# Graph propagation, layer normalisation and a top-two mixture of experts

A Trainium2 kernel in raw Bass, and a series of changes to it. Each change is traced through the code, then its result is given.

`build_setup` prepares the matrix scale factors and the normalised features and leaves arrays in DRAM scratch. `build_graph` walks 32 units, u = B * c + b, where c is one of four 512-column chunks and b one of eight batch entries. Sync loads the operands, vector scales the matrix, scalar and gpsimd split matrix and features into FP32R high and low parts, and tensor sums three products per block into one of two PSUM banks before projection, normalisation and routing. `build_experts` then runs E experts per unit with the `up_product` ahead of the `down_product` by LAG steps and R = 4 rotating buffers. Handovers between queues are ordered by counting semaphores, most of which count units, halves, quarters of a matrix chunk or experts; those of a DMA rise by 16.

## The inputs

The reference program's inputs, by name, type and shape:

~~~text
x: float32 [8, 2048, 128]
adj: float32 [2048, 2048]
L0_gnn_W: float32 [128, 128]
L0_ffn_router_w: float32 [8, 128]
L0_ffn_w1: float32 [8, 128, 128]
L0_ffn_b1: float32 [8, 128]
L0_ffn_w2: float32 [8, 128, 128]
L0_ffn_b2: float32 [8, 128]
~~~

## The kernel

This version passes the check below. Parts that the changes do not touch are left out, as marked.

~~~python
import concourse.bass as bass
from concourse import mybir
from contextlib import ExitStack
FP32 = mybir.dt.float32
FP32R = mybir.dt.float32r
U32 = mybir.dt.uint32
ALU = mybir.AluOpType
ACT = mybir.ActivationFunctionType
AX = mybir.AxisListType
P = 128
class Plan:
    pass
def gnn_moe_kernel(nc, x, adj, gnn_w, router_w, w1, b1, w2, b2, out):
    B, N, D = x.shape
    E = router_w.shape[0]
    MB = N // P
    CW = 512
    NC = N // CW
    Q = CW // P
    U = NC * B
    PAIRS = B // 2
    v = Plan()
# ... lines 23 to 26 left out
    v.s_dram = nc.dram_tensor("s_scratch", (NC, P, MB, CW), FP32, kind="Internal").ap()
    v.xn_dram = nc.dram_tensor("xn_scratch", (B, P, MB, D), FP32, kind="Internal").ap()
    v.z_dram = nc.dram_tensor("z_scratch", (U, P, 2, CW), FP32, kind="Internal").ap()
    v.c_dram = nc.dram_tensor("c_scratch", (U, 2 * E, CW), FP32, kind="Internal").ap()
    v.res_dram = nc.dram_tensor("res_scratch", (U, P, CW), FP32, kind="Internal").ap()
    ctx = ExitStack()
    with ctx:
        limit = nc.sbuf_usable_end
        cursor = [nc.sbuf_base]
        def sb(name, shape, dt, at=None):
            c = cursor if at is None else at
            size = 4
            for n in shape[1:]:
                size *= n
            c[0] = (c[0] + 63) // 64 * 64
            t = nc.alloc_sbuf_tensor_at(name, shape, dt, offset=c[0])
            c[0] += size
            return t
        def sem(name):
            return ctx.enter_context(nc.semaphore(name))
        v.banks = [ctx.enter_context(nc.psum_tensor(f"bank{i}", [P, 512], FP32)) for i in range(8)]
# ... lines 48 to 53 left out
        v.b1_sb = sb("b1_sb", [P, E], FP32)
        v.d_row = sb("d_row", [P, N], FP32)
        v.d_col = sb("d_col", [P, 2 * MB], FP32)
        base = cursor[0]
        at = [base]
        v.low = [sb(f"low{i}", [P, N], FP32, at) for i in range(3)]
        v.up = [sb(f"up{i}", [P, MB - 1, P], FP32, at) for i in range(3)]
        v.total = [sb(f"total{i}", [P, CW], FP32, at) for i in range(4)]
        v.s_low = [sb(f"s_low{i}", [P, N], FP32, at) for i in range(2)]
        v.s_up = [sb(f"s_up{i}", [P, MB - 1, P], FP32, at) for i in range(2)]
        v.deg_low = sb("deg_low", [P, MB, NC], FP32, at)
        v.deg_up = sb("deg_up", [P, MB, MB], FP32, at)
        v.deg_parts = sb("deg_parts", [P, 2, MB], FP32, at)
        v.deg = sb("deg", [P, MB], FP32, at)
        v.deg_pos = sb("deg_pos", [P, MB], FP32, at)
        v.deg_safe = sb("deg_safe", [P, MB], FP32, at)
        v.deg_root = sb("deg_root", [P, MB], FP32, at)
        v.d_inv = sb("d_inv", [P, MB], FP32, at)
        v.diag_d = sb("diag_d", [P, Q, P], FP32, at)
        v.x_in = [sb(f"x_in{i}", [P, MB, P], FP32, at) for i in range(2)]
        v.xn_out = [sb(f"xn_out{i}", [P, MB, P], FP32, at) for i in range(2)]
        v.stats0 = sb("stats0", [P, MB, 6], FP32, at)
        v.mv0 = [sb(f"mv0{i}", [P, MB, 2], FP32, at) for i in range(2)]
        v.var_eps0 = sb("var_eps0", [P, MB], FP32, at)
        v.rstd0 = sb("rstd0", [P, MB], FP32, at)
        assert at[0] <= limit, at
        at = [base]
        v.l_hi = [sb(f"l_hi{i}", [P, MB, CW], FP32R, at) for i in range(2)]
        v.l_lo = [sb(f"l_lo{i}", [P, MB, CW], FP32R, at) for i in range(2)]
        v.s_st = sb("s_st", [P, Q, CW], FP32, at)
        v.xn_in = [sb(f"xn_in{i}", [P, MB // 2, P], FP32, at) for i in range(2)]
        v.x_hi = [sb(f"x_hi{i}", [P, MB // 2, P], FP32R, at) for i in range(2)]
        v.x_lo = [sb(f"x_lo{i}", [P, MB // 2, P], FP32R, at) for i in range(2)]
        v.x_res = sb("x_res", [P, Q, P], FP32, at)
        v.y_t = sb("y_t", [P, CW], FP32, at)
        v.x1 = sb("x1", [P, Q, P], FP32, at)
        v.z = sb("z", [P, Q, P], FP32, at)
        v.res = sb("res", [P, Q, P], FP32, at)
        v.z_t = sb("z_t", [P, CW], FP32, at)
        v.z_hl = sb("z_hl", [P, 2, CW], FP32R, at)
        v.stats = sb("stats", [P, Q, 6], FP32, at)
        v.mv = sb("mv", [P, Q, 2], FP32, at)
        v.var_eps = sb("var_eps", [P, Q], FP32, at)
        v.rstd = sb("rstd", [P, Q], FP32, at)
        v.logits = sb("logits", [P, Q, E], FP32, at)
        v.top_val = sb("top_val", [P, Q, 8], FP32, at)
        v.top_idx = sb("top_idx", [P, Q, 8], U32, at)
        v.top_idx_f = sb("top_idx_f", [P, Q, 2], FP32, at)
        v.shifted = sb("shifted", [P, Q, E], FP32, at)
        v.expo = sb("expo", [P, Q, E], FP32, at)
        v.is_1st = sb("is_1st", [P, Q, E], FP32, at)
        v.is_2nd = sb("is_2nd", [P, Q, E], FP32, at)
        v.is_top = sb("is_top", [P, Q, E], FP32, at)
        v.picked = sb("picked", [P, Q, E], FP32, at)
        v.sum_all = sb("sum_all", [P, Q], FP32, at)
        v.sum_top = sb("sum_top", [P, Q], FP32, at)
        v.guarded = sb("guarded", [P, Q], FP32, at)
        v.inv_top = sb("inv_top", [P, Q], FP32, at)
        v.gate = sb("gate", [P, Q, E], FP32, at)
        v.gate_hl = sb("gate_hl", [P, Q, 2 * E], FP32, at)
        v.gate_t = sb("gate_t", [2 * E, CW], FP32, at)
        assert at[0] <= limit, at
        at = [base]
        v.w_raw = sb("w_raw", [P, 2, E, P], FP32, at)
# ... lines 118 to 130 left out
        R = v.R = 4
# ... lines 132 to 141 left out
def build_setup(nc, sem, v):
    B, N, D, E, MB, CW, NC, Q = v.B, v.N, v.D, v.E, v.MB, v.CW, v.NC, v.Q
# ... lines 144 to 167 left out
    def groups(k):
        out = [("low", k, g, Q * g, min(Q, k + 1 - Q * g)) for g in range(k // Q + 1)]
        out += [("up", k, g, Q * g, min(Q, k - Q * g)) for g in range((k + Q - 1) // Q)]
        return out
# ... lines 172 to 174 left out
    LNB = 4
    with nc.Block() as block:
# ... lines 177 to 198 left out
        @block.gpsimd
        def _(pool):
            pool.memset(ident[:, :], 0.0).then_inc(consts_made, 1)
            pool.memset(ones[:, :], 1.0).then_inc(consts_made, 1)
            pool.memset(v.neg_half[:, :], -0.5).then_inc(consts_made, 1)
            for e in range(E):
                pool.memset(v.iota_e[:, :, e:e + 1], float(e)).then_inc(consts_made, 1)
            pool.wait_ge(consts_made, 3 + E)
            pool.affine_select(out=ident[:, :], in_=ident[:, :], compare_op=ALU.not_equal, fill=1.0,
                               base=0, pattern=[[-1, P]], channel_multiplier=1).then_inc(consts_made, 1)
            pool.wait_ge(deg_ready, 6)
            pool.tensor_tensor(out=v.deg_root[:, :], in0=v.deg_safe[:, :], in1=v.neg_half[:, :],
                               op=ALU.pow).then_inc(root_ready, 1)
            with pool.Fori(0, B) as b:
                pool.wait_ge(ln_var, b + 1)
                pool.tensor_tensor(out=v.rstd0[:, :], in0=v.var_eps0[:, :], in1=v.neg_half[:, :],
                                   op=ALU.pow).then_inc(ln_rstd, 1)
        @block.scalar
        def _(act):
# ... lines 218 to 248 left out
            for c in range(NC):
                act.wait_ge(d_spread, c + 1)
                act.activation(v.d_row[:, c * CW:(c + 1) * CW], v.banks[4 + c % 2][:, :], ACT.Copy).then_inc(d_row_ready, 1)
            for s in range(2):
                act.wait_ge(low_out[s], 16 * sum(1 + (kk % Q != Q - 1 and kk >= Q) for kk in range(s, MB, 2)))
# ... lines 254 to 278 left out
        def _(dve):
# ... lines 280 to 311 left out
            dve.wait_ge(deg_ready, 7)
            for half in range(2):
                dve.tensor_scalar(v.d_col[:, half * MB:(half + 1) * MB], v.d_inv[:, :], -0.5, None, ALU.mult).then_inc(deg_ready, 1)
            for c in range(NC):
                if c:
# ... lines 317 to 320 left out
            def normalise(h, s):
# ... lines 322 to 332 left out
                for m in range(MB):
                    last = dve.tensor_scalar(v.xn_out[s][:, m, :], v.x_in[s][:, m, :], v.mv0[0][:, m, 0:1],
                                             v.rstd0[:, m:m + 1], ALU.subtract, ALU.mult)
                last.then_inc(xn_made, 1)
            for s in range(2):
# ... lines 338 to 342 left out
def wait(eng, semaphore, n):
    if not isinstance(n, int) or n > 0:
        eng.wait_ge(semaphore, n)
def build_graph(nc, sem, v):
    B, E, MB, CW, NC, Q, U, PAIRS = v.B, v.E, v.MB, v.CW, v.NC, v.Q, v.U, v.PAIRS
    ident = v.ident
    HB = MB // 2
    acc = [v.banks[0], v.banks[1]]
    ps_w, ps_z, ps_r, ps_c = v.banks[2], v.banks[3], v.banks[4], v.banks[5]
    xn_loaded = [sem(f"xn_loaded{i}") for i in range(2)]
    x_hi_done = sem("x_hi_done")
    x_lo_done = sem("x_lo_done")
    half_used = sem("half_used")
    s_loaded = sem("s_loaded")
    l_scaled = sem("l_scaled")
# ... lines 358 to 386 left out
    ROUTE_STEPS = 8
    def over_units(eng, body):
        for c in range(NC):
            for s in range(2):
                body(c, 0, s, B * c + s, False)
            end = PAIRS - (c == NC - 1)
            with eng.Fori(1, end) as p:
                for s in range(2):
                    body(c, p, s, 2 * p + (B * c + s), False)
        for s in range(2):
            body(NC - 1, PAIRS - 1, s, U - 2 + s, s == 1)
    with nc.Block() as block:
        @block.sync
        def _(sp):
            def load_s(c, r):
                first = (r + c) % NC * Q
                wait(sp, l_lo_done, NC * c + r)
                sp.dma_start(v.s_st[:, :, :], v.s_dram[c][:, first:first + Q, :]).then_inc(s_loaded, 16)
            def load_x(c, b, u, half):
                wait(sp, x_lo_done, 2 * u + half - 1)
                for i in range(2):
                    g = (c + 2 * half + i) % NC
                    sp.dma_start(v.xn_in[half][:, i * Q:(i + 1) * Q, :],
                                 v.xn_dram[b, :, g * Q:(g + 1) * Q, :]
                                 ).then_inc(xn_loaded[half], 16)
            load_s(0, 0)
            load_x(0, 0, 0, 0)
            load_s(0, 1)
            load_s(0, 2)
            load_x(0, 0, 0, 1)
            load_s(0, 3)
            for c, b in ((c, b) for c in range(NC) for b in range(B)):
                u = B * c + b
                if u:
                    load_x(c, b, u, 0)
                    load_x(c, b, u, 1)
                wait(sp, x1_done, u)
                sp.dma_start(v.x_res[:, :, :],
                             v.x[b, c * CW:(c + 1) * CW, :].rearrange("(q p) f -> p q f", p=P)
                             ).then_inc(x_res_in, 16)
                if b % 2 == 0 and c + 1 < NC:
                    load_s(c + 1, b // 2)
        @block.tensor
        def _(pe):
            def propagate(c, s, u, half, blocks):
                for i in blocks:
                    r = half * HB + i
                    xh, xl = v.x_hi[half][:, i, :], v.x_lo[half][:, i, :]
                    lh, ll = v.l_hi[c % 2][:, r, :], v.l_lo[c % 2][:, r, :]
                    pe.matmul(acc[s][:, :], xh, lh, start=(r == 0), stop=False)
                    pe.matmul(acc[s][:, :], xh, ll, start=False, stop=False)
                    last = pe.matmul(acc[s][:, :], xl, lh, start=False, stop=(r == MB - 1))
                if blocks[-1] == HB - 1:
                    last.then_inc(half_used, 1)
            def project(u):
                pe.wait_ge(acc_copied, u + 1)
                wait(pe, x1_done, u)
                for q in range(Q):
                    last = pe.matmul(ps_w[:, q * P:(q + 1) * P], v.y_t[:, q * P:(q + 1) * P], v.gnn_w_sb[:, :],
                                     start=True, stop=True)
                last.then_inc(w_done, 1)
            def turn_z(u):
                pe.wait_ge(z_done, u + 1)
                for q in range(Q):
                    last = pe.transpose(ps_z[:, q * P:(q + 1) * P], v.z[:, q, :], ident[:, :])
                last.then_inc(zt_done, 1)
            def route(u):
                pe.wait_ge(z_t_done, u + 1)
                wait(pe, logits_copied, u)
                for q in range(Q):
                    last = pe.matmul(ps_r[:, q * E:(q + 1) * E], v.z_t[:, q * P:(q + 1) * P], v.rwt_sb[:, :],
                                     start=True, stop=True)
                last.then_inc(logits_done, 1)
            def turn_gate(u):
                pe.wait_ge(gate_done, u + 1)
                wait(pe, gate_copied, u)
                for q in range(Q):
                    last = pe.transpose(ps_c[0:2 * E, q * P:(q + 1) * P], v.gate_hl[:, q, :], ident[:, :])
                last.then_inc(gate_turned, 1)
            def body(c, p, s, u, last):
                known = isinstance(u, int)
                if known and u == 0:
                    pe.wait_ge(l_lo_done, 1)
                elif known and s == 0 and p == 0:
                    pe.wait_ge(l_lo_done, NC * (c + 1))
                pe.wait_ge(x_lo_done, 2 * u + 1)
                wait(pe, acc_copied, u - 1)
                propagate(c, s, u, 0, range(0, Q))
                if not (known and u < 2):
                    turn_gate(u - 2)
                if not (known and u < 1):
                    project(u - 1)
                if known and u == 0:
                    pe.wait_ge(l_lo_done, 2)
                propagate(c, s, u, 0, range(Q, HB))
                pe.wait_ge(x_lo_done, 2 * u + 2)
                if known and u == 0:
                    pe.wait_ge(l_lo_done, 3)
                propagate(c, s, u, 1, range(0, Q))
                if not (known and u < 1):
                    turn_z(u - 1)
                if known and u == 0:
                    pe.wait_ge(l_lo_done, 4)
                propagate(c, s, u, 1, range(Q, HB))
                if not (known and u < 1):
                    route(u - 1)
            over_units(pe, body)
            turn_gate(U - 2)
            project(U - 1)
            turn_z(U - 1)
            route(U - 1)
            turn_gate(U - 1)
        @block.scalar
        def _(act):
            def l_high(c, r):
                act.wait_ge(l_made, NC * c + r + 1)
                if c >= 2:
                    act.wait_ge(half_used, 2 * B * (c - 1))
                act.activation(v.l_hi[c % 2][:, bass.ds(r * Q, Q), :], v.s_st[:, :, :], ACT.Copy).then_inc(l_hi_done, 1)
            def x_high(u, half, s):
                act.wait_ge(xn_loaded[half], 32 * u + 32)
                wait(act, half_used, 2 * u + half - 1)
                act.activation(v.x_hi[half][:, :, :], v.xn_in[half][:, :, :], ACT.Copy).then_inc(x_hi_done, 1)
            def copy_acc(u, s):
                act.wait_ge(half_used, 2 * u + 2)
                wait(act, w_done, u)
                act.activation(v.y_t[:, :], acc[s][:, :], ACT.Copy).then_inc(acc_copied, 1)
            def copy_z(u):
                act.wait_ge(zt_done, u + 1)
                wait(act, logits_done, u)
                wait(act, z_lo_done, u)
                act.activation(v.z_t[:, :], ps_z[:, :], ACT.Copy).then_inc(z_t_done, 1)
                wait(act, z_stored, 16 * u)
                act.wait_ge(z_t_done, u + 1)
                act.activation(v.z_hl[:, 0, :], v.z_t[:, :], ACT.Copy).then_inc(z_hi_done, 1)
            def copy_gate(u):
                act.wait_ge(gate_turned, u + 1)
                wait(act, gate_stored, 16 * u)
                act.activation(v.gate_t[:, :], ps_c[0:2 * E, :], ACT.Copy).then_inc(gate_copied, 1)
                act.wait_ge(gate_copied, u + 1)
                act.dma_start(v.c_dram[bass.ds(u, 1)].rearrange("a e n -> (a e) n"), v.gate_t[:, :]).then_inc(gate_stored, 16)
            def store_z(u):
                act.wait_ge(res_done, u + 1)
                act.dma_start(v.res_dram[bass.ds(u, 1)].rearrange("a p n -> (a p) n"),
                              v.res[:, :, :].rearrange("p q f -> p (q f)")).then_inc(res_stored, 16)
                act.wait_ge(z_hi_done, u + 1)
                act.wait_ge(z_lo_done, u + 1)
                act.dma_start(v.z_dram[bass.ds(u, 1)].rearrange("a p h n -> (a p) h n"),
                              v.z_hl[:, :, :].bitcast(FP32)).then_inc(z_stored, 16)
            def exps(u):
                act.wait_ge(shift_done, u + 1)
                act.activation(v.expo[:, :, :], v.shifted[:, :, :], ACT.Exp).then_inc(exp_done, 1)
            l_high(0, 0)
            x_high(0, 0, 0)
            l_high(0, 1)
            l_high(0, 2)
            def body(c, p, s, u, last):
                known = isinstance(u, int)
                x_high(u, 1, s)
                if known and u == 0:
                    l_high(0, 3)
                if not (known and u < 2):
                    exps(u - 2)
                if not (known and u < 2):
                    copy_gate(u - 2)
                if s == 1 and c + 1 < NC:
                    l_high(c + 1, p)
                if not (known and u < 1):
                    copy_z(u - 1)
                if not last:
                    x_high(u + 1, 0, 1 - s)
                if not (known and u < 1):
                    store_z(u - 1)
                copy_acc(u, s)
            over_units(act, body)
            exps(U - 2)
            copy_gate(U - 2)
            copy_z(U - 1)
            store_z(U - 1)
            exps(U - 1)
            copy_gate(U - 1)
            act.wait_ge(gate_stored, 16 * U)
            act.wait_ge(res_stored, 16 * U)
            act.wait_ge(z_stored, 16 * U)
        @block.gpsimd
        def _(pool):
            def l_low(c, r):
                pool.wait_ge(l_hi_done, NC * c + r + 1)
                pool.tensor_tensor(out=v.l_lo[c % 2][:, bass.ds(r * Q, Q), :], in0=v.s_st[:, :, :],
                                   in1=v.l_hi[c % 2][:, bass.ds(r * Q, Q), :].bitcast(FP32),
                                   op=ALU.subtract).then_inc(l_lo_done, 1)
            def x_low(u, half):
                pool.wait_ge(x_hi_done, 2 * u + half + 1)
                pool.tensor_tensor(out=v.x_lo[half][:, :, :], in0=v.xn_in[half][:, :, :],
                                   in1=v.x_hi[half][:, :, :].bitcast(FP32), op=ALU.subtract).then_inc(x_lo_done, 1)
            def rstds(u):
                pool.wait_ge(var_done, u + 1)
                pool.tensor_tensor(out=v.rstd[:, :], in0=v.var_eps[:, :], in1=v.neg_half[:, 0:Q],
                                   op=ALU.pow).then_inc(rstd_done, 1)
            l_low(0, 0)
            x_low(0, 0)
            l_low(0, 1)
            l_low(0, 2)
            def body(c, p, s, u, last):
                known = isinstance(u, int)
                x_low(u, 1)
                if known and u == 0:
                    l_low(0, 3)
                if not (known and u < 1):
                    rstds(u - 1)
                if s == 1 and c + 1 < NC:
                    l_low(c + 1, p)
                if not last:
                    x_low(u + 1, 0)
            over_units(pool, body)
            rstds(U - 1)
        @block.vector
        def _(dve):
            def make_l(c, r):
                dve.wait_ge(s_loaded, 16 * (NC * c + r + 1))
                diagonal = isinstance(r, int) and r == 0
                for j in range(Q):
                    last = dve.scalar_tensor_tensor(
                        out=v.s_st[:, j, :], in0=v.s_st[:, j, :], scalar=v.d_col[:, bass.ds((r + c) * Q + j, 1)],
                        in1=v.d_row[:, c * CW:(c + 1) * CW], op0=ALU.mult, op1=ALU.mult)
                if diagonal:
                    last.then_inc(l_scaled, 1)
                    dve.wait_ge(l_scaled, c + 1)
                    for j in range(Q):
                        part = v.s_st[:, j, j * P:(j + 1) * P]
                        last = dve.tensor_tensor(out=part, in0=part, in1=ident[:, :], op=ALU.add)
                last.then_inc(l_made, 1)
            def mid(u):
                dve.wait_ge(w_done, u + 1)
                dve.wait_ge(x_res_in, 16 * u + 16)
                wait(dve, res_done, u)
                dve.scalar_tensor_tensor(out=v.x1[:, :, :].rearrange("p q f -> p (q f)"), in0=ps_w[:, :], scalar=0.0,
                                         in1=v.x_res[:, :, :].rearrange("p q f -> p (q f)"),
                                         op0=ALU.max, op1=ALU.add).then_inc(x1_done, 1)
                dve.wait_ge(x1_done, u + 1)
                for q in range(Q):
                    last = dve.bn_stats(out=v.stats[:, q, :], in_=v.x1[:, q, :])
                dve.drain()
                for q in range(Q):
                    last = dve.bn_aggr(out=v.mv[:, q, :], in_=v.stats[:, q, :])
# ... lines 632 to 636 left out
                for q in range(Q):
                    last = dve.tensor_scalar(v.z[:, q, :], v.x1[:, q, :], v.mv[:, q, 0:1], v.rstd[:, q:q + 1],
                                             ALU.subtract, ALU.mult)
                last.then_inc(z_done, 1)
                dve.wait_ge(z_done, u + 1)
                wait(dve, res_stored, 16 * u)
                dve.tensor_tensor(out=v.res[:, :, :], in0=v.x1[:, :, :], in1=v.z[:, :, :], op=ALU.add).then_inc(res_done, 1)
            def z_low(u):
                dve.wait_ge(z_hi_done, u + 1)
                dve.tensor_tensor(out=v.z_hl[:, 1, :], in0=v.z_t[:, :], in1=v.z_hl[:, 0, :].bitcast(FP32),
                                  op=ALU.subtract).then_inc(z_lo_done, 1)
            def gates_first(u):
                dve.wait_ge(logits_done, u + 1)
# ... lines 650 to 659 left out
                dve.tensor_tensor(out=v.shifted[:, :, :], in0=logits[:, :, :], in1=v.top_val[:, :, 0:1].to_broadcast([P, Q, E]),
                                  op=ALU.subtract).then_inc(shift_done, 1)
            def gates_second(u):
                first = ROUTE_STEPS * u
# ... lines 664 to 689 left out
                wait(dve, gate_turned, u)
                dve.tensor_copy(v.gate_hl[:, :, 0:E].bitcast(FP32R), v.gate[:, :, :]).then_inc(gate_step, 1)
                dve.wait_ge(gate_step, 2 * u + 2)
                dve.tensor_tensor(out=v.gate_hl[:, :, E:2 * E].bitcast(FP32R), in0=v.gate[:, :, :],
                                  in1=v.gate_hl[:, :, 0:E], op=ALU.subtract).then_inc(gate_done, 1)
            for r in range(NC):
                make_l(0, r)
            def body(c, p, s, u, last):
                known = isinstance(u, int)
                if not (known and u < 2):
                    gates_second(u - 2)
                if not (known and u < 1):
                    mid(u - 1)
                    z_low(u - 1)
                if s == 0 and c + 1 < NC:
                    make_l(c + 1, p)
                if not (known and u < 1):
                    gates_first(u - 1)
            over_units(dve, body)
            gates_second(U - 2)
            mid(U - 1)
            z_low(U - 1)
            gates_first(U - 1)
            gates_second(U - 1)
def build_experts(nc, sem, v):
    B, E, CW, NC, Q, U, PAIRS, R = v.B, v.E, v.CW, v.NC, v.Q, v.U, v.PAIRS, v.R
    T = E * U
    ps_h = [v.banks[0], v.banks[1]]
    ps_g = [v.banks[2], v.banks[3]]
    ps_o = [v.banks[4], v.banks[5]]
    ps_t = v.banks[6]
    LAG = 2
    consts_made = sem("e_consts_made")
    weights_in = [sem(f"weights_in{i}") for i in range(2)]
    b2_in = sem("b2_in")
    w_hi_made = sem("w_hi_made")
    w_lo_made = sem("w_lo_made")
    c_cleared = sem("c_cleared")
    z_in = [sem(f"z_in{i}") for i in range(2)]
    c_in = [sem(f"c_in{i}") for i in range(2)]
    r_in = [sem(f"r_in{i}") for i in range(2)]
    h_done = sem("h_done")
    g_done = sem("g_done")
    gelu_done = sem("gelu_done")
    gated_done = sem("gated_done")
    hi_done = sem("hi_done")
    lo_done = sem("lo_done")
    o_done = sem("o_done")
    ot_copied = sem("ot_copied")
    o_turned = sem("o_turned")
    fin_done = sem("fin_done")
    stored = [sem(f"stored{i}") for i in range(2)]
    def over_units(eng, body):
        for s in range(2):
            body(0, s, s)
        with eng.Fori(1, U // 2) as h:
            for s in range(2):
                body(h, s, 2 * h + s)
    with nc.Block() as block:
        @block.sync
        def _(sp):
            sp.dma_start(v.w_raw[:, 0, :, :], v.w1.rearrange("e d h -> d e h")).then_inc(weights_in[0], 16)
            sp.dma_start(v.w_raw[:, 1, :, :], v.w2.rearrange("e h d -> h e d")).then_inc(weights_in[1], 16)
            sp.wait_ge(consts_made, 3)
            for half in range(2):
                sp.dma_start(v.b2_raw[half * E:(half + 1) * E, :], v.b2).then_inc(b2_in, 16)
            sp.wait_ge(c_cleared, 2)
            def body(h, s, u):
                if not isinstance(u, int):
                    u = sp.snap(u)
                wait(sp, h_done, E * (u - 1) if isinstance(u, int) else E * u - E)
                sp.dma_start(v.z_e[s][:, :, :].bitcast(FP32),
                             v.z_dram[bass.ds(u, 1)].rearrange("a p h n -> (a p) h n")).then_inc(z_in[s], 16)
                wait(sp, o_done, E * (u - 1) - E + 1 if isinstance(u, int) else E * u - 2 * E + 1)
                wait(sp, g_done, E * (u - 1) if isinstance(u, int) else E * u - E)
                sp.dma_start(v.c_e[s][0:2 * E, :].bitcast(FP32),
                             v.c_dram[bass.ds(u, 1)].rearrange("a e n -> (a e) n")).then_inc(c_in[s], 16)
                wait(sp, fin_done, u - 1)
                sp.dma_start(v.r_e[s][:, :],
                             v.res_dram[bass.ds(u, 1)].rearrange("a p n -> (a p) n")).then_inc(r_in[s], 16)
            over_units(sp, body)
        @block.gpsimd
        def _(pool):
            pool.memset(v.pick_raw[:, :, :], 0.0).then_inc(consts_made, 1)
            pool.memset(v.c_zero[:, :], 0.0).then_inc(consts_made, 1)
            pool.memset(v.b2_raw[:, :], 0.0).then_inc(consts_made, 1)
            for half in range(2):
                pool.wait_ge(consts_made, 3 + half)
                pool.affine_select(out=v.pick_raw[:, :, :], in_=v.pick_raw[:, :, :], compare_op=ALU.not_equal,
                                   fill=1.0, base=-half * E, pattern=[[-1, E], [0, P]],
                                   channel_multiplier=1).then_inc(consts_made, 1)
            def store(h, s, u):
                pool.wait_ge(fin_done, u + 1)
                if isinstance(u, int):
                    b, n = u % B, u // B * CW
                else:
                    b, n = u & (B - 1), (u // B) * CW
                rows = v.out[bass.ds(b, 1)][:, bass.ds(n, CW), :]
                pool.dma_start(rows.rearrange("a (q p) f -> p (a q) f", p=P),
                               v.fin[s][:, :].rearrange("p (q f) -> p q f", f=P)).then_inc(stored[s], 16)
            over_units(pool, store)
            for s in range(2):
                pool.wait_ge(stored[s], 16 * (U // 2))
        @block.tensor
        def _(pe):
            def up_product(s, u, e):
                t = E * u + e
                k = e % 2
                if e == 0:
                    pe.wait_ge(z_in[s], 8 * u + (16 - 8 * s))
                    pe.wait_ge(c_in[s], 8 * u + (16 - 8 * s))
                wait(pe, gelu_done, t - 1)
                pe.matmul(ps_h[k][:, :], v.w1_hi[:, e, :], v.z_e[s][:, 0, :], start=True, stop=False)
                pe.matmul(ps_h[k][:, :], v.w1_hi[:, e, :], v.z_e[s][:, 1, :], start=False, stop=False)
                pe.matmul(ps_h[k][:, :], v.w1_lo[:, e, :], v.z_e[s][:, 0, :], start=False, stop=True).then_inc(h_done, 1)
                wait(pe, gated_done, t - 1)
                pe.matmul(ps_g[k][:, :], v.pick[:, e, :], v.c_e[s][:, :], start=True, stop=True).then_inc(g_done, 1)
            def down_product(s, u, e):
                t = E * u + e
                if e == 0:
                    wait(pe, ot_copied, u - 1)
                    pe.matmul(ps_o[s][:, :], v.b2_hi[:, :], v.c_e[s][:, :], start=True, stop=False)
                    pe.matmul(ps_o[s][:, :], v.b2_lo[:, :], v.c_e[s][:, :], start=False, stop=False)
                pe.wait_ge(lo_done, t + 1)
                hi, lo = v.g_hi[e % R], v.g_lo[e % R]
                pe.matmul(ps_o[s][:, :], v.w2_hi[:, e, :], hi[:, :], start=False, stop=False)
                pe.matmul(ps_o[s][:, :], v.w2_hi[:, e, :], lo[:, :], start=False, stop=False)
                pe.matmul(ps_o[s][:, :], v.w2_lo[:, e, :], hi[:, :], start=False, stop=(e == E - 1)).then_inc(o_done, 1)
            def turn_out(u):
                pe.wait_ge(ot_copied, u + 1)
                wait(pe, fin_done, u)
                for q in range(Q):
                    last = pe.transpose(ps_t[:, q * P:(q + 1) * P], v.o_t[:, q * P:(q + 1) * P], v.ident[:, :])
                last.then_inc(o_turned, 1)
            pe.wait_ge(w_hi_made, 4)
            pe.wait_ge(w_lo_made, 3)
            def body(h, s, u):
                known = isinstance(u, int)
                for e in range(E):
                    up_product(s, u, e)
                    if e >= LAG:
                        down_product(s, u, e - LAG)
                    elif not (known and u == 0):
                        down_product(1 - s, u - 1, E + e - LAG)
                    if e == 4 and not (known and u == 0):
                        turn_out(u - 1)
            over_units(pe, body)
            for e in range(E - LAG, E):
                down_product(1, U - 1, e)
            turn_out(U - 1)
        @block.scalar
        def _(act):
            for i, half in enumerate((v.w1_hi, v.w2_hi)):
                act.wait_ge(weights_in[i], 16)
                act.activation(half[:, :, :], v.w_raw[:, i, :, :], ACT.Copy).then_inc(w_hi_made, 1)
            act.wait_ge(b2_in, 32)
            act.activation(v.b2_hi[:, :], v.b2_raw[:, :], ACT.Copy).then_inc(w_hi_made, 1)
            act.wait_ge(consts_made, 5)
            act.activation(v.pick[:, :, :], v.pick_raw[:, :, :], ACT.Copy).then_inc(w_hi_made, 1)
            def gelu(u, e):
                t = E * u + e
                act.wait_ge(h_done, t + 1)
                wait(act, gated_done, t - R + 1)
                act.activation(v.act_h[e % R][:, :], ps_h[e % 2][:, :], ACT.Gelu,
                               bias=v.b1_sb[:, e:e + 1]).then_inc(gelu_done, 1)
            def high(u, e):
                t = E * u + e
                act.wait_ge(gated_done, t + 1)
                wait(act, o_done, t - R + 1)
                act.activation(v.g_hi[e % R][:, :], v.gated[e % R][:, :], ACT.Copy).then_inc(hi_done, 1)
            def copy_out(u, s):
                act.wait_ge(o_done, E * u + E)
                wait(act, o_turned, u)
                act.activation(v.o_t[:, :], ps_o[s][:, :], ACT.Copy).then_inc(ot_copied, 1)
            def body(h, s, u):
                known = isinstance(u, int)
                for e in range(E):
                    gelu(u, e)
                    if e >= 1:
                        high(u, e - 1)
                    elif not (known and u == 0):
                        high(u - 1, E - 1)
                    if e == 3 and not (known and u == 0):
                        copy_out(u - 1, 1 - s)
            over_units(act, body)
# ... lines 875 to 877 left out
        def _(dve):
# ... lines 879 to 881 left out
            for i, (hi, lo) in enumerate(((v.w1_hi, v.w1_lo), (v.w2_hi, v.w2_lo))):
                dve.wait_ge(w_hi_made, i + 1)
                dve.tensor_tensor(out=lo[:, :, :], in0=v.w_raw[:, i, :, :], in1=hi[:, :, :].bitcast(FP32),
                                  op=ALU.subtract).then_inc(w_lo_made, 1)
            dve.wait_ge(w_hi_made, 3)
            dve.tensor_tensor(out=v.b2_lo[:, :], in0=v.b2_raw[:, :], in1=v.b2_hi[:, :].bitcast(FP32),
                              op=ALU.subtract).then_inc(w_lo_made, 1)
            def scale(u, e):
                t = E * u + e
                dve.wait_ge(gelu_done, t + 1)
                dve.wait_ge(g_done, t + 1)
                wait(dve, hi_done, t - R + 1)
                dve.tensor_tensor(out=v.gated[e % R][:, :], in0=ps_g[e % 2][:, :], in1=v.act_h[e % R][:, :],
                                  op=ALU.mult).then_inc(gated_done, 1)
            def low(u, e):
                dve.wait_ge(hi_done, E * u + e + 1)
                dve.tensor_tensor(out=v.g_lo[e % R][:, :], in0=v.gated[e % R][:, :],
                                  in1=v.g_hi[e % R][:, :].bitcast(FP32), op=ALU.subtract).then_inc(lo_done, 1)
            def finish(u, s):
                dve.wait_ge(o_turned, u + 1)
                dve.wait_ge(r_in[s], 8 * u + (16 - 8 * s))
                wait(dve, stored[s], 8 * u - 8 * s)
                dve.tensor_tensor(out=v.fin[s][:, :], in0=ps_t[:, :], in1=v.r_e[s][:, :], op=ALU.add).then_inc(fin_done, 1)
            def body(h, s, u):
                known = isinstance(u, int)
                for e in range(E):
                    scale(u, e)
                    if e >= 1:
                        low(u, e - 1)
                    elif not (known and u == 0):
                        low(u - 1, E - 1)
                    if e == 6 and not (known and u == 0):
                        finish(u - 1, 1 - s)
            over_units(dve, body)
            low(U - 1, E - 1)
            finish(U - 1, 1)
_INS = ["x", "adj", "L0_gnn_W", "L0_ffn_router_w", "L0_ffn_w1", "L0_ffn_b1", "L0_ffn_w2", "L0_ffn_b2"]
def kernel(**inputs):
# ... lines 920 to 924 left out
    for name in _INS:
        a = np.ascontiguousarray(inputs[name])
        arrays[f"in_{name}"] = a
        args.append(nc.dram_tensor(f"in_{name}", a.shape, mybir.dt.from_np(a.dtype), kind="ExternalInput").ap())
    args.append(nc.dram_tensor("out", inputs["x"].shape, FP32, kind="ExternalOutput").ap())
# ... lines 930 to 933 left out
~~~

## The check

Each version is built for the chip and then run in the instruction-level simulator with its race detector on. The run must end, and the outputs must be finite and agree with the reference within bounds. A version can fail by a data race (a PSUM bank conflict among them), a semaphore race, a deadlock, NaN or inf, wrong values, a read of memory that it has not written, or a refusal by the build. The simulator fills memory that was never written with NaN and refuses most reads of bytes that still belong to an earlier tile.

## Change 1, to the kernel above

This one passes the check and is taken as given; a later change starts from it.

~~~diff
--- before.py
+++ after.py
@@ -82,8 +82,8 @@
         v.l_lo = [sb(f"l_lo{i}", [P, MB, CW], FP32R, at) for i in range(2)]
         v.s_st = sb("s_st", [P, Q, CW], FP32, at)
         v.xn_in = [sb(f"xn_in{i}", [P, MB // 2, P], FP32, at) for i in range(2)]
-        v.x_hi = [sb(f"x_hi{i}", [P, MB // 2, P], FP32R, at) for i in range(2)]
-        v.x_lo = [sb(f"x_lo{i}", [P, MB // 2, P], FP32R, at) for i in range(2)]
+        v.x_hi = [sb(f"x_hi{i}", [P, MB // 2, P], FP32R, at) for i in range(4)]
+        v.x_lo = [sb(f"x_lo{i}", [P, MB // 2, P], FP32R, at) for i in range(4)]
         v.x_res = sb("x_res", [P, Q, P], FP32, at)
         v.y_t = sb("y_t", [P, CW], FP32, at)
         v.x1 = sb("x1", [P, Q, P], FP32, at)
@@ -417,9 +417,9 @@
             load_s(0, 3)
             for c, b in ((c, b) for c in range(NC) for b in range(B)):
                 u = B * c + b
-                if u:
-                    load_x(c, b, u, 0)
-                    load_x(c, b, u, 1)
+                if u + 1 < U:
+                    for half in range(2):
+                        load_x((u + 1) // B, (u + 1) % B, u + 1, half)
                 wait(sp, x1_done, u)
                 sp.dma_start(v.x_res[:, :, :],
                              v.x[b, c * CW:(c + 1) * CW, :].rearrange("(q p) f -> p q f", p=P)
@@ -431,7 +431,7 @@
             def propagate(c, s, u, half, blocks):
                 for i in blocks:
                     r = half * HB + i
-                    xh, xl = v.x_hi[half][:, i, :], v.x_lo[half][:, i, :]
+                    xh, xl = v.x_hi[2 * s + half][:, i, :], v.x_lo[2 * s + half][:, i, :]
                     lh, ll = v.l_hi[c % 2][:, r, :], v.l_lo[c % 2][:, r, :]
                     pe.matmul(acc[s][:, :], xh, lh, start=(r == 0), stop=False)
                     pe.matmul(acc[s][:, :], xh, ll, start=False, stop=False)
@@ -505,8 +505,8 @@
                 act.activation(v.l_hi[c % 2][:, bass.ds(r * Q, Q), :], v.s_st[:, :, :], ACT.Copy).then_inc(l_hi_done, 1)
             def x_high(u, half, s):
                 act.wait_ge(xn_loaded[half], 32 * u + 32)
-                wait(act, half_used, 2 * u + half - 1)
-                act.activation(v.x_hi[half][:, :, :], v.xn_in[half][:, :, :], ACT.Copy).then_inc(x_hi_done, 1)
+                wait(act, half_used, 2 * u + half - 3)
+                act.activation(v.x_hi[2 * s + half][:, :, :], v.xn_in[half][:, :, :], ACT.Copy).then_inc(x_hi_done, 1)
             def copy_acc(u, s):
                 act.wait_ge(half_used, 2 * u + 2)
                 wait(act, w_done, u)
@@ -539,23 +539,23 @@
             l_high(0, 0)
             x_high(0, 0, 0)
             l_high(0, 1)
+            x_high(0, 1, 0)
             l_high(0, 2)
+            l_high(0, 3)
             def body(c, p, s, u, last):
                 known = isinstance(u, int)
-                x_high(u, 1, s)
-                if known and u == 0:
-                    l_high(0, 3)
+                if not last:
+                    x_high(u + 1, 0, 1 - s)
                 if not (known and u < 2):
                     exps(u - 2)
+                if not last:
+                    x_high(u + 1, 1, 1 - s)
                 if not (known and u < 2):
                     copy_gate(u - 2)
                 if s == 1 and c + 1 < NC:
                     l_high(c + 1, p)
                 if not (known and u < 1):
                     copy_z(u - 1)
-                if not last:
-                    x_high(u + 1, 0, 1 - s)
-                if not (known and u < 1):
                     store_z(u - 1)
                 copy_acc(u, s)
             over_units(act, body)
@@ -575,29 +575,29 @@
                 pool.tensor_tensor(out=v.l_lo[c % 2][:, bass.ds(r * Q, Q), :], in0=v.s_st[:, :, :],
                                    in1=v.l_hi[c % 2][:, bass.ds(r * Q, Q), :].bitcast(FP32),
                                    op=ALU.subtract).then_inc(l_lo_done, 1)
-            def x_low(u, half):
+            def x_low(u, half, s):
                 pool.wait_ge(x_hi_done, 2 * u + half + 1)
-                pool.tensor_tensor(out=v.x_lo[half][:, :, :], in0=v.xn_in[half][:, :, :],
-                                   in1=v.x_hi[half][:, :, :].bitcast(FP32), op=ALU.subtract).then_inc(x_lo_done, 1)
+                pool.tensor_tensor(out=v.x_lo[2 * s + half][:, :, :], in0=v.xn_in[half][:, :, :],
+                                   in1=v.x_hi[2 * s + half][:, :, :].bitcast(FP32), op=ALU.subtract).then_inc(x_lo_done, 1)
             def rstds(u):
                 pool.wait_ge(var_done, u + 1)
                 pool.tensor_tensor(out=v.rstd[:, :], in0=v.var_eps[:, :], in1=v.neg_half[:, 0:Q],
                                    op=ALU.pow).then_inc(rstd_done, 1)
             l_low(0, 0)
-            x_low(0, 0)
+            x_low(0, 0, 0)
             l_low(0, 1)
+            x_low(0, 1, 0)
             l_low(0, 2)
+            l_low(0, 3)
             def body(c, p, s, u, last):
-                known = isinstance(u, int)
-                x_low(u, 1)
-                if known and u == 0:
-                    l_low(0, 3)
-                if not (known and u < 1):
+                if not last:
+                    x_low(u + 1, 0, 1 - s)
+                if not (isinstance(u, int) and u < 1):
                     rstds(u - 1)
+                if not last:
+                    x_low(u + 1, 1, 1 - s)
                 if s == 1 and c + 1 < NC:
                     l_low(c + 1, p)
-                if not last:
-                    x_low(u + 1, 0)
             over_units(pool, body)
             rstds(U - 1)
         @block.vector
@@ -718,7 +718,7 @@
     ps_g = [v.banks[2], v.banks[3]]
     ps_o = [v.banks[4], v.banks[5]]
     ps_t = v.banks[6]
-    LAG = 2
+    LAG = 3
     consts_made = sem("e_consts_made")
     weights_in = [sem(f"weights_in{i}") for i in range(2)]
     b2_in = sem("b2_in")
~~~

## Change 2, to the kernel above

~~~diff
--- before.py
+++ after.py
@@ -417,9 +417,9 @@
             load_s(0, 3)
             for c, b in ((c, b) for c in range(NC) for b in range(B)):
                 u = B * c + b
-                if u:
-                    load_x(c, b, u, 0)
-                    load_x(c, b, u, 1)
+                if u + 1 < U:
+                    for half in range(2):
+                        load_x((u + 1) // B, (u + 1) % B, u + 1, half)
                 wait(sp, x1_done, u)
                 sp.dma_start(v.x_res[:, :, :],
                              v.x[b, c * CW:(c + 1) * CW, :].rearrange("(q p) f -> p q f", p=P)
~~~

The change makes the sync queue issue both load_x calls for unit u + 1, rather than for unit u, ahead of the x_res load of unit u. Two things are to be checked: whether load_x's wait on x_lo_done covers the last read of the xn_in half being refilled, and whether x_res and load_s, queued behind that wait, are needed by nothing that the wait depends on.

`load_x` for unit u + 1 waits for `x_lo_done` to reach 2(u + 1) + half - 1 = 2u + half + 1. Gpsimd issues the splits in order of unit and half, so that count belongs to `x_low(u, half)`, a reader of `xn_in[half]`. It starts only after `x_high(u, half, s)`, the other reader, has raised `x_hi_done`. Both reads have ended before the refill. With the loads ahead of the loop and the guard `u + 1 < U`, each half is filled 32 times, once per unit.

The later wait needs `x_low(u, 1)` and `x_high(u, 1, s)`, each the first entry of body u on its queue. They need the load of unit u, issued one sync iteration earlier or before the loop, and the bodies of u - 1.

The `x_res` load of unit u is read by `mid(u)` in vector's body u + 1. The `load_s` of an even b feeds `make_l(c + 1, p)` in vector's body u and `l_high(c + 1, p)` in scalar's body u + 1. The bodies of u - 1 use neither, and `load_s(0, 3)` stands before the loop, so no edge returns to the wait.

Verdict: it passes the check.

Result: the version passed the check.

## Change 3, on top of change 1

~~~diff
--- before.py
+++ after.py
@@ -431,7 +431,7 @@
             def propagate(c, s, u, half, blocks):
                 for i in blocks:
                     r = half * HB + i
-                    xh, xl = v.x_hi[2 * s + half][:, i, :], v.x_lo[2 * s + half][:, i, :]
+                    xh, xl = v.x_hi[half][:, i, :], v.x_lo[half][:, i, :]
                     lh, ll = v.l_hi[c % 2][:, r, :], v.l_lo[c % 2][:, r, :]
                     pe.matmul(acc[s][:, :], xh, lh, start=(r == 0), stop=False)
                     pe.matmul(acc[s][:, :], xh, ll, start=False, stop=False)
~~~

The change makes propagate index x_hi and x_lo by half alone, while x_high and x_low go on indexing them by 2 * s + half. Two things are to be checked: whether propagate reads, for units of either parity, the buffers that x_high and x_low filled for that unit, and whether x_high's wait on half_used covers every earlier read of the buffer it overwrites.

For unit 0, s is 0: `x_high` fills `x_hi[0]` and `x_hi[1]`, and `propagate` reads those two. For unit 1, s is 1: `x_high` and `x_low` fill entries 2 and 3, while `propagate` now reads entries 0 and 1, which hold unit 0's features. Odd units therefore multiply the wrong data. That fault would appear only when the outputs are compared; the ordering fault below is met during the run.

The first body for u = 1 on scalar starts with `x_high(u + 1, 0, 1 - s)`, which is `x_high(2, 0, 0)` and overwrites `x_hi[0]`. It waits for `half_used` 2 * 2 + 0 - 3 = 1, the count raised by unit 0's half 0. `copy_acc(0, 0)`, earlier on that queue, waited for 2, so scalar is ordered after unit 0 and no further.

Unit 1's half 0 matmuls into `acc[1]` now read `x_hi[0]` too, and their end is count 3. The other wait, `xn_loaded[0]`, follows `x_low(1, 0, 1)`, which those matmuls themselves wait for. Nothing orders the read of `x_hi[0]` before the write, so the two race.

Verdict: it fails with a data race.

Result: the version failed with a data race.

~~~text
RaceCondition: Single-core race (core 0)
WRITE(x_hi0_97) without proper synchronization with prior op READ(x_hi0_97) which is PE instruction #310, but this WRITE is only synchronized with PE instructions through #308.
Prior Instruction I-1800 :  PE Matmult out=[dt.float32@bank1_set:[[512, 128], [1, 512]]] in=[dt.float32r@l_lo0_92_set:[[8192, 128], [1, 512]], dt.float32r@x_hi0_97_set:[[1024, 128], [1, 128]]] start_tensor_calc=False stop_tensor_calc=False tile_size=(128, 128) tile_position=(0, 0) 
Current Instruction I-3215 : ACT Activation wait:S[half_used]>=1 out=[dt.float32r@x_hi0_97_set:[[1024, 128], [1, 1024]]] in=[dt.float32@xn_in0_95_set:[[1024, 128], [1, 1024]], 0, 1, 0] func=ActivationFunctionType.Copy  update:S[x_hi_done]++1
~~~

## Change 4, to the kernel above

~~~diff
--- before.py
+++ after.py
@@ -718,7 +718,7 @@
     ps_g = [v.banks[2], v.banks[3]]
     ps_o = [v.banks[4], v.banks[5]]
     ps_t = v.banks[6]
-    LAG = 2
+    LAG = 3
     consts_made = sem("e_consts_made")
     weights_in = [sem(f"weights_in{i}") for i in range(2)]
     b2_in = sem("b2_in")
~~~

The change sets LAG in build_experts from 2 to 3, so that each down_product is issued one expert later on the tensor queue. Two things are to be checked: whether the R buffers of g_hi and g_lo, with high's wait on o_done, allow the longer lag without overwrite or deadlock, and whether a unit's last down_product is issued before anything that waits on copy_out and turn_out.

`high` for t = E * u + e writes `g_hi[e % R]`, with R = 4, after waiting for `o_done` t - 3, the count raised by `down_product` for t - 4. `low` writes `g_lo` only after `hi_done` t + 1, so the same count protects it. Step t on tensor now issues `up_product` for t and `down_product` for t - 3, which puts t - 4 at step t - 1. Inside the loop, `high` for t follows `gelu` for t + 1, which needs `up_product` of step t + 1. The Trainium skill's page "TensorE: Matmul & The Clock Gate" has matmuls completing in program order, so the `o_done` wait is already met.

In the other direction, `down_product` for t - 3 waits for `low` of t - 3, behind `scale` of t - 2, fed by `up_product` two steps earlier. No cycle forms.

A unit's last call, expert E - 1, is issued at the next unit's e = 2, since E + 2 - 3 = E - 1. `copy_out` waits for it at `e == 3` on scalar, and `turn_out` awaits `ot_copied` at `e == 4`. After the loop, `range(E - LAG, E)` runs the three remaining experts before `turn_out(U - 1)`.

Verdict: it passes the check.

Result: the version passed the check.
